# A change to a kernel

A Trainium2 kernel in raw Bass. Each change is traced through the code before it is run; then its result is given, and at the end why.

## The inputs

From the reference program:

~~~python
kernel_name = 'mk_perceiver_d1_seqx_r2_09b28c'
~~~

The reference program's inputs, by name, type and shape:

~~~text
x: float32 [8, 128, 512]
ctx_1024: float32 [8, 2048, 512]
L0_xattn_Wq: float32 [512, 512]
L0_xattn_Wk: float32 [512, 512]
L0_xattn_Wv: float32 [512, 512]
L0_xattn_Wo: float32 [512, 512]
L0_xattn_bo: float32 [512]
L0_attn_wq: float32 [512, 1024]
L0_attn_wk_down: float32 [512, 64]
L0_attn_wv_down: float32 [512, 64]
L0_attn_wk_up: float32 [32, 128]
L0_attn_wv_up: float32 [32, 128]
L0_attn_wo: float32 [1024, 512]
L0_ffn_Wg: float32 [512, 8]
L0_ffn_Wu: float32 [8, 512, 1024]
L0_ffn_Wd: float32 [8, 1024, 512]
L0_ffn_W1: float32 [512, 1024]
L0_ffn_W2: float32 [1024, 512]
~~~

## The kernel

This version passes the check below. Parts that the changes do not touch are left out, as marked.

~~~python
from contextlib import ExitStack
import concourse.bass as bass
from concourse import mybir
F32 = mybir.dt.float32
F32R = mybir.dt.float32r
U32 = mybir.dt.uint32
ALU = mybir.AluOpType
ACT = mybir.ActivationFunctionType
AX_X = mybir.AxisListType.X
P = 128
EPS = 1e-5
B, T, D = 8, 128, 512
# ... lines 13 to 16 left out
E, F = 8, 1024
MAX_TILES = B * T // P + (2 * B * T - E) // P + E
DC = D // P
# ... lines 20 to 25 left out
AHEAD = 1
CH = 8
def weight_chunk(up, down, i):
    if i < DC:
        return up[:, i, :]
    return down[:, 2 * (i - DC):2 * (i - DC) + 2, :].rearrange("p f n -> p (f n)")
def weight_source(up_ap, down_ap, i):
    if i < DC:
        return up_ap[i * P:(i + 1) * P, :]
    return down_ap[2 * (i - DC) * P:2 * (i - DC + 1) * P, :].rearrange("(f p) n -> p f n", p=P)
def raw_chunk(raw_u, raw_d, i):
    if i < DC:
        return raw_u[:, i, :]
    return raw_d[:, 2 * (i - DC):2 * (i - DC) + 2, :]
def cross_attention(nc, x_ap, ctx_ap, wq_ap, wk_ap, wv_ap, q_dram, o_dram, rows_dram):
    with ExitStack() as ctx:
        def sb(name, shape, dt):
            return ctx.enter_context(nc.sbuf_tensor(name, shape, dt))
        def sem(name):
            return ctx.enter_context(nc.semaphore(name))
        wk = sb("wk", [P, 2, DC, D], F32R)
        wv = sb("wv", [P, 2, DC, D], F32R)
# ... lines 48 to 51 left out
        vt = sb("vt", [P, MT, D], F32)
        qa = sb("qa", [P, XH, T], F32R)
        qb = sb("qb", [P, XH, T], F32R)
# ... lines 55 to 58 left out
        one = sb("one", [P, 1], F32)
        zero = sb("zero", [P, D], F32)
# ... lines 61 to 70 left out
        x_all = probs[:, :, :].rearrange("p a (b d) -> p (a b) d", d=D)
# ... lines 72 to 94 left out
        raw_in = [sem("raw_in0"), sem("raw_in1")]
        hi_done = sem("hi_done")
# ... lines 97 to 117 left out
        HT = HB * T
# ... lines 119 to 124 left out
        def _(sp):
            sp.dma_start(x_all[:, 0:HB], x_ap[0:HB].rearrange("b t d -> t b d")).then_inc(x_in[0], 16)
            sp.dma_start(wq, wq_ap.rearrange("(c p) n -> p c n", p=P)).then_inc(wq_in, 16)
            for n in range(NW):
                w_ap, c = (wk_ap, wv_ap)[n // 2], 2 * (n % 2)
                if n >= 2:
                    sp.wait_ge(split_done, n - 1)
                sp.dma_start(stage[:, n % 2], w_ap[c * P:(c + 2) * P, :].rearrange("(c p) n -> p c n", p=P)) \
                    .then_inc(raw_in[n % 2], 16)
            sp.wait_ge(zero_ok, 1)
            for n in range(B * T // P, MAX_TILES + 2):
                sp.dma_start(rows_dram[n], zero[:, :]).then_inc(zeroed, 16)
            with sp.Fori(0, B) as b:
                for k in range(LB):
                    sp.wait_ge(split_done, b * LB + (NW + k - 1))
                    sp.dma_start(stage[:, k % 2],
                                 ctx_ap[bass.ds(b, 1), k // 2, :, 2 * (k % 2):2 * (k % 2) + 2, :]
                                 .rearrange("o p c m -> (o p) c m")).then_inc(raw_in[k % 2], 16)
            sp.wait_ge(zeroed, 16 * (MAX_TILES + 2 - B * T // P))
        @block.gpsimd
        def _(pool):
            for count in (s_done, exp_done, pT_even, pT_odd, r_copied, on_done, o_stored):
                pool.sem_inc(count, AHEAD)
            pool.memset(zero[:, :], 0.0).then_inc(zero_ok, 1)
            pool.memset(one[:, :], 1.0).then_inc(ident_ok, 1)
# ... lines 150 to 152 left out
            pool.affine_select(out=ident[:, :], in_=ident[:, :], compare_op=ALU.not_equal, fill=1.0, base=0,
                               pattern=[[-1, P]], channel_multiplier=1).then_inc(ident_ok, 1)
            pool.wait_ge(ident_ok, 4)
            def split(hi, lo, slot, loads, before):
                pool.wait_ge(raw_in[slot], loads)
                nc.gpsimd.tensor_tensor(hi, stage[:, slot], one[:, 0:1].unsqueeze(2).broadcast_to([P, 2, QT]),
                                        ALU.mult).then_inc(hi_done, 1)
                pool.wait_ge(hi_done, before + 1)
                nc.gpsimd.tensor_tensor(lo, stage[:, slot], hi, ALU.subtract).then_inc(split_done, 1)
# ... lines 162 to 169 left out
            with pool.Fori(0, B) as b:
# ... lines 171 to 177 left out
        def _(pe):
# ... lines 179 to 203 left out
            with pe.Fori(0, B) as b:
                def scores(h):
                    for j in range(4):
                        if h == 0:
                            pe.wait_ge(k_lo, b * (NQ * PAIRS) + ((NQ - 1) * PAIRS + j + 1))
                        else:
                            pe.wait_ge(exp_done, AHEAD + b * (2 * XH) + (2 * (h - 1) + j // 2 + 1))
# ... lines 211 to 215 left out
                pe.wait_ge(exp_done, AHEAD + b * (2 * XH))
# ... lines 217 to 235 left out
                def transposes(h):
                    e = h % 2
                    for j in range(4):
                        if j % 2 == 0:
                            pe.wait_ge(exp_done, AHEAD + b * (2 * XH) + (2 * h + j // 2 + 1))
# ... lines 241 to 243 left out
                        elif n == 2:
                            pe.wait_ge(r_copied, b + AHEAD)
                        else:
                            h3, j3 = (n - 3) // 4, (n - 3) % 4
                            pe.wait_ge((pT_even, pT_odd)[h3 % 2], AHEAD + b * MT + (4 * (h3 // 2) + j3 + 1))
# ... lines 249 to 252 left out
                def values(p, part):
                    if p == 0 and part == 0:
                        pe.wait_ge(on_done, AHEAD + b)
                        pe.wait_ge(v_copied, (b + 1) * MT)
                    pe.wait_ge(pT_even, AHEAD + b * MT + (4 * p + 2 * (part + 1)))
                    pe.wait_ge(pT_odd, AHEAD + b * MT + (4 * p + 2 * (part + 1)))
# ... lines 259 to 284 left out
        def _(act):
            act.dma_start(x_all[:, HB:B], x_ap[HB:B].rearrange("b t d -> t b d")).then_inc(x_in[1], 16)
            act.sem_inc(proj_done, 2 * GQ)
# ... lines 288 to 299 left out
            with act.Fori(0, B) as b:
                act.wait_ge(s_done, AHEAD + b * (2 * XH))
                for w, dst in enumerate((qa, qb)):
                    d = dst[:, :, :].bitcast(F32).rearrange("p (h e) t -> p h e t", e=2)
                    for e in range(2):
                        for to in range(2):
                            act.dma_start(d[to * XD:(to + 1) * XD, :, e, :],
                                          q_dram[w, :, e * XD:(e + 1) * XD, bass.ds(b * T, T)]
# ... lines 308 to 336 left out
                act.wait_ge(on_done, AHEAD + b + 1)
                act.dma_start(o_dram[bass.ds(b, 1)].rearrange("o p h t -> (o p) h t"), on[:, :, :]) \
                    .then_inc(o_stored, 16)
            act.wait_ge(o_stored, AHEAD + 16 * B)
        @block.vector
        def _(dve):
            for half in range(2):
# ... lines 344 to 352 left out
                nc.vector.tensor_scalar(rstd[:, half * HB:(half + 1) * HB], mv[:, half * HB:(half + 1) * HB, 1], EPS,
                                        None, ALU.add).then_inc(bn_done, 1)
            for n in range(B):
                if n % HB == 0:
                    dve.wait_ge(rstd_done, n // HB + 1)
                nc.vector.tensor_scalar(x_all[:, n, :], x_all[:, n, :], mv[:, n, 0:1], rstd[:, n:n + 1],
                                        ALU.subtract, ALU.mult).then_inc(xn_done, 1)
# ... lines 360 to 364 left out
            for half in range(2):
                for i in range(HB):
# ... lines 367 to 370 left out
                    nc.vector.tensor_copy(xnT[:, :, i * T:(i + 1) * T], ps_t[:, n % 2, :, :]).then_inc(xT_copied, 1)
                for p in range(PAIRS):
                    q_low(half * PAIRS + p)
            with dve.Fori(0, B) as b:
# ... lines 375 to 382 left out
                def maxes(h):
                    for j in range(2):
                        dve.wait_ge(s_done, AHEAD + b * (2 * XH) + (2 * h + j + 1))
# ... lines 386 to 388 left out
                    nc.vector.tensor_scalar(nmax[:, h:h + 1], smax[:, h, 0:1], smax[:, h, 1:2], -X_SCALE,
                                            ALU.max, ALU.mult).then_inc(nmax_done, 1)
# ... lines 391 to 398 left out
                dve.wait_ge(exp_done, AHEAD + (b + 1) * (2 * XH))
                nc.vector.tensor_tensor(rtot[:, :], rsum[:, :, 0], rsum[:, :, 1], ALU.add).then_inc(sum_done, 1)
# ... lines 401 to 405 left out
                dve.wait_ge(o_stored, AHEAD + b * 16)
                dve.wait_ge(r_done, b + 1)
                nc.vector.tensor_copy(on[:, :, :], ps_r).then_inc(r_copied, 1)
                dve.wait_ge(r_copied, b + (AHEAD + 1))
                nc.vector.tensor_tensor(on[:, :, :], ps_o[:, :, :], on[:, :, :], ALU.mult).then_inc(on_done, 1)
def self_attention(nc, x_ap, bo_ap, wxo_ap, wq_ap, wkd_ap, wvd_ap, wku_ap, wvu_ap, wo_ap, wg_ap, up_ap, down_ap,
                   o_dram, rows_dram, x2, xn3, logits, raw_u, raw_d, hu, hd, raw_in, hi_done, one):
    with ExitStack() as ctx:
        def sb(name, shape, dt=F32):
            return ctx.enter_context(nc.sbuf_tensor(name, shape, dt))
        def sem(name):
            return ctx.enter_context(nc.semaphore(name))
        HB = B // 2
        RL = REP * LAT
        wxo = sb("wxo", [P, PAIRS, D])
        wq = sb("wq2", [P, DC, SH * SD])
        wo = sb("wo2", [P, SH, D])
# ... lines 423 to 427 left out
        wqlT = sb("wqlT", [P, SKV, D])
        wql = sb("wql", [P, DC, SKV, RL])
        wol = sb("wol", [P, SKV, D])
        wg = sb("wg", [P, DC, E])
        bo = sb("bo", [P, D])
# ... lines 433 to 437 left out
        hold = sb("hold", [P, 1])
        o_in = sb("o_in", [P, B, PAIRS, P])
        xnT = sb("xnT", [P, B, DC, T])
        qlT = sb("qlT", [P, SKV, B * T])
        vl = sb("vl", [P, B, SKV * LAT])
        sm = sb("sm", [P, 2, SKV, REP, T])
        pT = sb("pT2", [P, SKV, REP, T])
        uT = sb("uT", [P, SKV, T])
# ... lines 446 to 453 left out
        wqT = qlT[:, :, :].rearrange("p g (a n) -> p (g a) n", n=D)
# ... lines 455 to 513 left out
        def copy(ins, name):
            ins.then_inc(copied[PLACE[name][0]], 1)
# ... lines 516 to 522 left out
        consts = sem("consts")
# ... lines 524 to 540 left out
        def _(sp):
            sp.dma_start(wxo[:, :, :], wxo_ap.rearrange("(c p) n -> p c n", p=P)).then_inc(wxo_in, 16)
            sp.dma_start(bo[:, :], bo_ap.rearrange("(a n) -> a n", a=1).broadcast_to([P, D])).then_inc(bo_in, 16)
            for i, ap in enumerate((wku_ap, wvu_ap)):
                sp.dma_start(wup[:, i, :], ap).then_inc(wup_in, 16)
            sp.dma_start(wq[:, :, :], wq_ap.rearrange("(c p) n -> p c n", p=P)).then_inc(wq_in, 16)
            for w, ap in ((wkd, wkd_ap), (wvd, wvd_ap)):
                sp.dma_start(w[:, :, :], ap.rearrange("(c p) n -> p c n", p=P)).then_inc(wkv_in, 16)
            sp.dma_start(wo[:, :, :], wo_ap.rearrange("(c p) n -> p c n", p=P)).then_inc(wo_in, 16)
            sp.dma_start(wg[:, :, :], wg_ap.rearrange("(c p) n -> p c n", p=P)).then_inc(wg_in, 16)
            for i in range(CH):
                sp.dma_start(raw_chunk(raw_u, raw_d, i), weight_source(up_ap[0], down_ap[0], i)) \
                    .then_inc(raw_in[i], 16)
            sp.wait_ge(xn_done, 2 * B)
            sp.dma_start(rows_dram[0:B].rearrange("s t d -> t s d"), xn3[:, :, :]).then_inc(xn3_stored, 16)
            sp.wait_ge(xn3_stored, 16)
            for i in range(CH):
                sp.wait_ge(raw_in[i], 16)
        @block.gpsimd
        def _(pool):
            pool.memset(mhalf[:, :], -0.5).then_inc(consts, 1)
            pool.memset(ident[:, :], 0.0).then_inc(consts, 1)
            pool.memset(mask[:, :], 0.0).then_inc(consts, 1)
            pool.memset(one[:, :], 1.0).then_inc(one_set, 1)
            pool.wait_ge(consts, 3)
            pool.affine_select(out=ident[:, :], in_=ident[:, :], compare_op=ALU.not_equal, fill=1.0, base=0,
                               pattern=[[-1, P]], channel_multiplier=1).then_inc(consts, 1)
            pool.affine_select(out=mask[:, :], in_=mask[:, :], compare_op=ALU.is_ge, fill=-(2.0 ** 100), base=0,
                               pattern=[[-1, P]], channel_multiplier=1).then_inc(consts, 1)
            pool.wait_ge(bo_in, 16)
            pool.wait_ge(x_got, 16)
            for s in range(B):
                nc.gpsimd.tensor_tensor(x2[:, s, :], x2[:, s, :], bo[:, :], ALU.add).then_inc(xb_done, 1)
# ... lines 574 to 578 left out
            for s in range(B):
# ... lines 580 to 583 left out
                pool.wait_ge(raw_in[s], 16)
                nc.gpsimd.tensor_tensor(weight_chunk(hu, hd, s), weight_chunk(raw_u, raw_d, s),
                                        one[:, 0:1].broadcast_to([P, F]), ALU.mult).then_inc(hi_done, 1)
        @block.tensor
        def _(pe):
# ... lines 589 to 601 left out
            def turn_norm(name, s, wait):
                await_empty(pe, name)
                pe.wait_ge(xn_done, wait)
                transpose_all(name, [xn3[:, s, c * P:(c + 1) * P] for c in range(DC)])
# ... lines 606 to 656 left out
            def scores(s):
                half = s // HB
                for g in range(SKV):
# ... lines 660 to 665 left out
                    fill(nc.tensor.matmul(bank(name), qlT[:, g, s * T:(s + 1) * T], kl[:, s % HB, g, :],
                                          start=False, stop=True), name)
            def attend(s):
# ... lines 669 to 674 left out
                for g in range(SKV):
                    await_copied(pe, f"pT{s}{g}")
                    for r in range(REP):
                        mm = nc.tensor.matmul(bank(f"u{s}")[r * LAT:(r + 1) * LAT, g * T:(g + 1) * T],
# ... lines 679 to 685 left out
            def gate(s):
                await_empty(pe, f"lg{s}")
                await_copied(pe, f"x3T{s}")
                fill(accumulate(bank(f"lg{s}")[:, 0:E], [(x3T[:, s % 2, c, :], wg[:, c, :]) for c in range(DC)]),
# ... lines 690 to 693 left out
            pe.wait_ge(consts, 5)
# ... lines 695 to 747 left out
        def _(act):
# ... lines 749 to 758 left out
            def spread_keys(half, g):
                name = f"kl{half}{g}"
                await_filled(act, name)
                for r in range(REP):
                    rows = slice(r * LAT, (r + 1) * LAT)
                    ins = nc.scalar.activation(kl[rows, :, g, r * T:(r + 1) * T],
                                               bank(name)[rows, :].rearrange("p (s t) -> p s t", s=HB), ACT.Copy)
                copy(ins, name)
            def exps(s):
                par = s % 2
                for g in range(SKV):
                    act.wait_ge(nmx_done, s * SKV + (g + 1))
                    for r in range(REP):
                        ins = nc.scalar.activation(sm[:, par, g, r, :], bank(f"sc{s}{g}")[:, r * T:(r + 1) * T],
                                                   ACT.Exp, bias=nmx[:, par, g, r:r + 1], scale=S_SCALE,
                                                   accum_out=sums[:, par, g, r:r + 1])
                    copy(ins, f"sc{s}{g}")
            for n, (a, b) in enumerate(((0, 1), (1, 2), (2, B))):
                act.dma_start(o_in[:, a:b], o_dram[a:b].rearrange("s p h t -> p s h t")).then_inc(o_got[n], 16)
                if n == 0:
                    act.dma_start(x2[:, :, :], x_ap.rearrange("s t d -> t s d")).then_inc(x_got, 16)
            act.wait_ge(consts, 5)
# ... lines 781 to 805 left out
            for g in range(SKV):
                take(f"ql0{g}", qlT[:, g, 0:HB * T])
            exps(0)
            exps(1)
            for s in range(B):
# ... lines 811 to 813 left out
                if s == 2:
                    for g in range(SKV):
                        take(f"ql1{g}", qlT[:, g, HB * T:B * T])
# ... lines 817 to 826 left out
        def _(dve):
            steps = [0]
            def link(ins):
                steps[0] += 1
                ins.then_inc(dve_step, 1)
                dve.wait_ge(dve_step, steps[0])
# ... lines 833 to 842 left out
            def add(name, s):
                par = s % 2
                await_filled(dve, name)
                copy(nc.vector.tensor_tensor(x2[:, s, :], bank(name), x2[:, s, :], ALU.add), name)
                await_copied(dve, name)
                nc.vector.memset(hold[:, :], 0.0)
                link(nc.vector.bn_stats(stats[:, par, :], x2[:, s, :]))
                nc.vector.memset(hold[:, :], 0.0)
                link(nc.vector.bn_aggr(mv[:, par, :], stats[:, par, :]))
                nc.vector.tensor_scalar(rstd[:, par, :], mv[:, par, 1:2], EPS, None, ALU.add).then_inc(var_done, 1)
            def norm(s, n):
                par = s % 2
                dve.wait_ge(rstd_done, n + 1)
                nc.vector.tensor_scalar(xn3[:, s, :], x2[:, s, :], mv[:, par, 0:1], rstd[:, par, :], ALU.subtract,
                                        ALU.mult).then_inc(xn_done, 1)
            def maxes(s):
                par = s % 2
                for g in range(SKV):
                    await_filled(dve, f"sc{s}{g}")
                    link(nc.vector.tensor_reduce(mx[:, par, g, :], bank(f"sc{s}{g}")
                                                 .rearrange("p (r t) -> p r t", r=REP), AX_X, ALU.max))
                    nc.vector.tensor_scalar(nmx[:, par, g, :], mx[:, par, g, :], -S_SCALE, None, ALU.mult) \
                        .then_inc(nmx_done, 1)
            def normalise(s):
                par = s % 2
                for g in range(SKV):
                    await_copied(dve, f"sc{s}{g}")
                    link(nc.vector.reciprocal(inv[:, par, g, :], sums[:, par, g, :]))
                    t = sm[:, par, g]
                    nc.vector.tensor_tensor(t, t, inv[:, par, g, :].unsqueeze(2).broadcast_to([P, REP, T]),
                                            ALU.mult).then_inc(p_done, 1)
            for s in range(B):
                dve.wait_ge(xb_done, s + 1)
                add(f"out{s}", s)
                if s:
                    norm(s - 1, s - 1)
            norm(B - 1, B - 1)
            maxes(0)
            maxes(1)
            normalise(0)
            for s in range(B):
                take(f"pT{s}1", pT[:, 1])
                take(f"u{s}", uT[:, :, :])
                if s + 1 < B:
                    normalise(s + 1)
                add(f"wo{s}", s)
                if s == 2:
                    norm(s, B + s)
                if s + 2 < B:
                    maxes(s + 2)
                if s != 2:
                    norm(s, B + s)
                if s >= HB:
                    await_filled(dve, f"lg{s - HB}")
                    copy(nc.vector.tensor_copy(logits[:, s - HB, :], bank(f"lg{s - HB}")[:, 0:E]), f"lg{s - HB}")
# ... lines 898 to 904 stand in the diff
        def sem(name):
            return ctx.enter_context(nc.semaphore(name))
        FC = F // P
        NT = B * T // P
        NH = F // 512
        hu = [hu0, sb("hu1", [P, DC, F], F32R)]
        hd = [hd0, sb("hd1", [P, FC, D], F32R)]
        lu = [sb(f"lu{i}", [P, DC, F], F32R) for i in range(2)]
        ld = [sb(f"ld{i}", [P, FC, D], F32R) for i in range(2)]
        ident = sb("ident3", [P, P])
        before = sb("before", [P, P])
        ones = sb("ones3", [P, P])
        row = sb("row", [P, D])
        rowT_h = sb("rowT_h", [P, DC, P], F32R)
        rowT_l = sb("rowT_l", [P, DC, P], F32R)
        g = sb("g", [P, NH, 512])
# ... lines 921 to 928 stand in the diff
        lmax = sb("lmax", [P, NT])
        den = sb("den", [P, NT])
        rden = sb("rden3", [P, NT])
        top = sb("top", [P, NT, 8])
        index = sb("index", [P, NT, 8], U32)
        index_f = sb("index_f", [P, NT, 2])
        weight = sb("weight", [P, NT, 2])
        hit = sb("hit", [P, 2, NT, E])
        both = sb("both", [P, NT, E])
        rank = sb("rank", [P, NT, E])
        earlier = sb("earlier", [P, NT + 1, E])
        full = sb("full", [P, E, NT - 1])
        n_tiles = sb("n_tiles", [P, E])
        first = sb("first", [P, E + 1])
        first_i = sb("first_i", [P, E + 1], U32)
        slot = sb("slot", [P, 2, NT])
        slot_i = sb("slot_i", [P, 2, NT], U32)
        up_ps = ctx.enter_context(nc.psum_tensor("up_ps", [P, NH, 512], F32))
        gT_ps = ctx.enter_context(nc.psum_tensor("gT_ps", [P, NH, 4, P], F32))
        down_ps = ctx.enter_context(nc.psum_tensor("down_ps", [P, D], F32))
        rowT_ps = ctx.enter_context(nc.psum_tensor("rowT_ps", [P, DC, P], F32))
        rank_ps = ctx.enter_context(nc.psum_tensor("rank_ps", [P, NT, E], F32, ))
        total_ps = ctx.enter_context(nc.psum_tensor("total_ps", [P, 512], F32))
        consts = sem("consts3")
        route = sem("route")
        e_done = sem("e_done")
        hits_done = sem("hits_done")
        counted = sem("counted")
        slots_done = sem("slots_done")
        firsts_done = sem("firsts_done")
        rows_sent = sem("rows_sent")
        row_in = sem("row_in")
        rowT_done = sem("rowT_done")
        rowTh_done = sem("rowTh_done")
        rowTl_done = sem("rowTl_done")
        up_done = sem("up_done")
        gelu_done = sem("gelu_done")
        gT_done = sem("gT_done")
        gTh_done = sem("gTh_done")
        gTl_done = sem("gTl_done")
# ... lines 969 to 977 stand in the diff
            lo = eng.value_load(first_i[0:1, bass.ds(e, 1)], min_val=NT, max_val=MAX_TILES)
            hi = eng.value_load(first_i[0:1, bass.ds(e + 1, 1)], min_val=NT + 1, max_val=MAX_TILES)
            return lo, hi
        @block.sync
        def _(sp):
            def load_raw(s):
                for i in range(CH):
# ... lines 985 to 1017 stand in the diff
                    pool.indirect_dma_start(
# ... lines 1019 to 1038 stand in the diff
                pe.wait_ge(row_in, n * 16 + 16)
                pe.wait_ge(rowTh_done, n + AHEAD)
                pe.wait_ge(rowTl_done, n + AHEAD)
                for c in range(DC):
                    mm = nc.tensor.transpose(rowT_ps[:, c, :], row[:, c * P:(c + 1) * P], ident[:, :])
                mm.then_inc(rowT_done, 1)
            def turn_hidden(t, n):
                pe.wait_ge(gelu_done, t * 2 + (n + 1))
                pe.wait_ge(gTl_done, t * 2 + (n + 2 * AHEAD - 1))
                for i in range(4):
                    mm = nc.tensor.transpose(gT_ps[:, n, i, :], g[:, n, i * P:(i + 1) * P], ident[:, :])
                mm.then_inc(gT_done, 1)
            def tile(t, par, chunks):
                wu, wd, ru, rd = hu[par], hd[par], lu[par], ld[par]
                pe.wait_ge(hi_done, chunks + DC)
                for n in range(NH):
                    cols = slice(n * 512, (n + 1) * 512)
                    if n == 0:
                        pe.wait_ge(rowTh_done, t + (AHEAD + 1))
                    for c in range(DC):
                        nc.tensor.matmul(up_ps[:, n, :], rowT_h[:, c, :], wu[:, c, cols], start=(c == 0), stop=False)
                    if n == 0:
                        pe.wait_ge(rowTl_done, t + (AHEAD + 1))
                    for c in range(DC):
                        nc.tensor.matmul(up_ps[:, n, :], rowT_l[:, c, :], wu[:, c, cols], start=False, stop=False)
                for n in range(NH):
                    cols = slice(n * 512, (n + 1) * 512)
                    for c in range(DC):
                        if n == 0:
                            pe.wait_ge(lo_done, chunks + (c + 1))
                        mm = nc.tensor.matmul(up_ps[:, n, :], rowT_h[:, c, :], ru[:, c, cols], start=False,
                                              stop=(c == DC - 1))
                    mm.then_inc(up_done, 1)
                turn_hidden(t, 0)
                turn(t + 1)
                turn_hidden(t, 1)
                pe.wait_ge(hi_done, chunks + CH)
                pe.wait_ge(y_copied, t + AHEAD)
                for f in range(FC):
                    if f % 4 == 0:
                        pe.wait_ge(gTh_done, t * 2 + (f // 4 + 1))
                    nc.tensor.matmul(down_ps[:, :], gT_h[:, f, :], wd[:, f, :], start=(f == 0), stop=False)
                for f in range(FC):
                    if f % 4 == 0:
                        pe.wait_ge(gTl_done, t * 2 + (f // 4 + 2 * AHEAD + 1))
                    nc.tensor.matmul(down_ps[:, :], gT_l[:, f, :], wd[:, f, :], start=False, stop=False)
                for f in range(FC):
                    if f % 2 == 0:
# ... lines 1087 to 1093 stand in the diff
            pe.wait_ge(hits_done, 1)
            nc.tensor.matmul(rank_ps[:, :, :], before[:, :], both[:, :, :], start=True, stop=True)
            nc.tensor.matmul(total_ps[:, 0:NT * E], ones[:, :], both[:, :, :], start=True, stop=True) \
                .then_inc(counted, 1)
            with pe.Fori(2, NT) as t:
                tile(t, 0, 0)
            pe.wait_ge(firsts_done, 1)
            with pe.Fori(0, E // 2) as j:
                for k in range(2):
                    with pe.Fori(*bounds(pe, j * 2 + k)) as t:
                        tile(t, 1 - k, j * (2 * CH) + CH * (k + 1))
        @block.scalar
        def _(act):
            def load_row(n):
                act.dma_start(row[:, :], rows_dram[bass.ds(n, 1)].rearrange("o p d -> (o p) d")).then_inc(row_in, 16)
# ... lines 1109 to 1117 stand in the diff
                    if i == DC and first is not None:
                        act.wait_ge(down_done, first)
                    nc.scalar.activation(weight_chunk(hu[s % 2], hd[s % 2], i), weight_chunk(raw_u, raw_d, i), ACT.Copy) \
                        .then_inc(hi_done, 1)
            def tile(t, before_load=None):
                for n in range(NH):
                    act.wait_ge(up_done, t * 2 + (n + 1))
                    nc.scalar.activation(g[:, n, :], up_ps[:, n, :], ACT.Gelu).then_inc(gelu_done, 1)
                for n in range(NH):
                    act.wait_ge(gT_done, t * 2 + (n + 1))
                    nc.scalar.activation(gT_h[:, 4 * n:4 * n + 4, :], gT_ps[:, n], ACT.Copy).then_inc(gTh_done, 1)
                round_row(t + 1)
                if before_load:
                    before_load()
                load_row(t + 2)
            act.sem_inc(rowTh_done, AHEAD)
            act.dma_start(row[:, :], rows_dram[0]).then_inc(row_in, 16)
            round_row(0)
            load_row(1)
            act.wait_ge(route, 2)
            nc.scalar.activation(probs[:, :, :], probs[:, :, :], ACT.Exp).then_inc(e_done, 1)
            for t in range(2):
                tile(t)
            round_weights(1, None)
            with act.Fori(2, NT - 2) as t:
                tile(t)
            tile(NT - 2, lambda: act.wait_ge(rows_sent, 16 * 2 * NT))
            tile(NT - 1)
            act.wait_ge(firsts_done, 1)
            for e in range(E):
# ... lines 1148 to 1156 stand in the diff
            def link(ins):
                steps[0] += 1
                ins.then_inc(route, 1)
                dve.wait_ge(route, steps[0])
            def row_rest(n):
                dve.wait_ge(rowTh_done, n + (AHEAD + 1))
                nc.vector.tensor_tensor(rowT_l[:, :, :], rowT_ps[:, :, :], rowT_h[:, :, :], ALU.subtract) \
                    .then_inc(rowTl_done, 1)
            def hidden_rest(t):
                for n in range(NH):
                    dve.wait_ge(gTh_done, t * 2 + (n + 1))
                    nc.vector.tensor_tensor(gT_l[:, 4 * n:4 * n + 4, :], gT_ps[:, n], gT_h[:, 4 * n:4 * n + 4, :],
                                            ALU.subtract).then_inc(gTl_done, 1)
            def add_shared(t):
                dve.wait_ge(down_done, t + 1)
                x2t = x2[:, bass.ds(t, 1), :].rearrange("p o d -> p (o d)")
                nc.vector.tensor_tensor(x2t, down_ps[:, :], x2t, ALU.add).then_inc(y_copied, 1)
            def spread(ap):
                return ap.unsqueeze(2).broadcast_to([P, NT, E])
            dve.sem_inc(rowTl_done, AHEAD)
            dve.sem_inc(gTl_done, 2 * AHEAD)
            dve.sem_inc(y_copied, AHEAD)
# ... lines 1179 to 1185 stand in the diff
                                        weight_chunk(hu[0], hd[0], i), ALU.subtract).then_inc(lo_done, 1)
            hidden_rest(0)
            row_rest(1)
            add_shared(0)
            dve.wait_ge(e_done, 1)
            link(nc.vector.tensor_reduce(den[:, :], probs[:, :, :], AX_X, ALU.add))
            link(nc.vector.reciprocal(rden[:, :], den[:, :]))
            link(nc.vector.tensor_tensor(probs[:, :, :], probs[:, :, :], spread(rden[:, :]), ALU.mult))
            for t in range(NT):
                last = nc.vector.max(top[:, t, :], probs[:, t, :])
            link(last)
            for t in range(NT):
# ... lines 1198 to 1204 stand in the diff
            nc.vector.tensor_tensor(both[:, :, :], hit[:, 0], hit[:, 1], ALU.add).then_inc(hits_done, 1)
            link(nc.vector.tensor_tensor(den[:, :], top[:, :, 0], top[:, :, 1], ALU.add))
# ... lines 1207 to 1212 stand in the diff
            row_rest(2)
            add_shared(1)
            dve.wait_ge(counted, 1)
            for t in range(NT):
                link(nc.vector.tensor_tensor(earlier[:, t + 1, :], total_ps[:, t * E:(t + 1) * E], earlier[:, t, :],
                                             ALU.add))
            link(nc.vector.tensor_tensor(full[:, :, :], earlier[:, NT, :].unsqueeze(2).broadcast_to([P, E, NT - 1]),
                                         thr[:, :].unsqueeze(1).broadcast_to([P, E, NT - 1]), ALU.is_gt))
            link(nc.vector.tensor_reduce(n_tiles[:, :], full[:, :, :], AX_X, ALU.add))
            for e in range(E):
                link(nc.vector.tensor_scalar(first[:, e + 1:e + 2], n_tiles[:, e:e + 1], first[:, e:e + 1], 1.0,
                                             ALU.add, ALU.add))
            nc.vector.tensor_copy(first_i[:, :], first[:, :]).then_inc(firsts_done, 1)
            link(nc.vector.tensor_tensor(rank[:, :, :], rank_ps[:, :, :], earlier[:, 0:NT, :], ALU.add))
            link(nc.vector.scalar_tensor_tensor(out=rank[:, :, :], in0=first[:, 0:E].unsqueeze(1)
                                                .broadcast_to([P, NT, E]), scalar=float(P), in1=rank[:, :, :],
                                                op0=ALU.mult, op1=ALU.add))
            for k in range(2):
                link(nc.vector.tensor_tensor(hit[:, k], hit[:, k], rank[:, :, :], ALU.mult))
                link(nc.vector.tensor_reduce(slot[:, k, :], hit[:, k], AX_X, ALU.add))
            nc.vector.tensor_copy(slot_i[:, :, :], slot[:, :, :]).then_inc(slots_done, 1)
            with dve.Fori(2, NT) as t:
                hidden_rest(t)
                row_rest(t + 1)
                add_shared(t)
            dve.wait_ge(firsts_done, 1)
            with dve.Fori(0, E) as e:
                with dve.Fori(*bounds(dve, e)) as t:
# ... lines 1241 to 1258 stand in the diff
        x2 = ctx.enter_context(nc.sbuf_tensor("x2", [P, B, D], F32))
        xn3 = ctx.enter_context(nc.sbuf_tensor("xn3", [P, B, D], F32))
        logits = ctx.enter_context(nc.sbuf_tensor("logits", [P, B, E], F32))
        raw_u = ctx.enter_context(nc.sbuf_tensor("raw_u", [P, DC, F], F32))
        raw_d = ctx.enter_context(nc.sbuf_tensor("raw_d", [P, F // P, D], F32))
        hu = ctx.enter_context(nc.sbuf_tensor("hu0", [P, DC, F], F32R))
        hd = ctx.enter_context(nc.sbuf_tensor("hd0", [P, F // P, D], F32R))
        one = ctx.enter_context(nc.sbuf_tensor("one2", [P, 1], F32))
        raw_in = [ctx.enter_context(nc.semaphore(f"raw_in_w{i}")) for i in range(CH)]
# ... lines 1268 to 1274 stand in the diff
    from concourse import mybir as _mybir
    from concourse.bass_utils import run_bass_kernel_spmd as _run
    a = {k: _np.asarray(v) for k, v in inputs.items()}
    ctx_t = a["ctx_1024"].reshape(B, NQ, QT, DC, P).transpose(0, 1, 4, 3, 2)
    laid = [
        ("x", a["x"]), ("ctx", ctx_t), ("xq", a["L0_xattn_Wq"]), ("xk", a["L0_xattn_Wk"]),
        ("xv", a["L0_xattn_Wv"]), ("xo", a["L0_xattn_Wo"]), ("xbo", a["L0_xattn_bo"]),
        ("sq", a["L0_attn_wq"]), ("skd", a["L0_attn_wk_down"]), ("svd", a["L0_attn_wv_down"]),
        ("sku", a["L0_attn_wk_up"]), ("svu", a["L0_attn_wv_up"]), ("so", a["L0_attn_wo"]),
        ("gate", a["L0_ffn_Wg"]),
        ("up", _np.concatenate([a["L0_ffn_W1"][None], a["L0_ffn_Wu"]])),
        ("down", _np.concatenate([a["L0_ffn_W2"][None], a["L0_ffn_Wd"]])),
    ]
    nc = _bacc.Bacc("TRN2", target_bir_lowering=False, num_devices=1, dynamic_dma_scratch_size=4096)
    arrays, args = {}, []
    for name, v in laid:
        v = _np.ascontiguousarray(v)
        arrays[f"in_{name}_dram"] = v
        args.append(nc.dram_tensor(f"in_{name}_dram", v.shape, _mybir.dt.from_np(v.dtype), kind="ExternalInput").ap())
    args.append(nc.dram_tensor("out_0_dram", (B, T, D), _mybir.dt.float32, kind="ExternalOutput").ap())
    perceiver_block(nc, *args)
    r = _run(nc, [arrays], core_ids=[0])
    return r.results[0]["out_0_dram"]
~~~

## The check

Each version is built for the chip and then run in the instruction-level simulator with its race detector on. The run must end, and the outputs must be finite and agree with the reference within bounds. A version can fail by a data race, a semaphore race, a deadlock, NaN or inf, wrong values, a read of memory that it has not written, or a refusal by the build. The simulator fills memory that was never written with NaN and refuses most reads of bytes that still belong to an earlier tile. The race detector takes semaphore waits and drains, with what follows from them, as order. Queue order serves between TensorE's matmuls and transposes, except in the row-tile case below; on another engine it does not order a compute instruction's write after an earlier compute instruction's read, whatever the distance. It also counts as data races, when nothing orders them, two engines on one PSUM bank and 32-partition quadrant, reads included; two matmuls from different row tiles of one tiling mode into one bank and quadrant; and two Pool instructions in which different Q7 cores both read or both write the same 16 partitions, the cores being counted from each operand's start partition. A wait on an engine's compute instruction covers its earlier compute instructions. Most reads of SBUF or PSUM bytes last written under another tensor's name are refused, padding included.

## Change 1, to the kernel above

~~~diff
--- before.py
+++ after.py
@@ -898,7 +898,7 @@
             for s in range(4, B):
                 await_filled(dve, f"lg{s}")
                 copy(nc.vector.tensor_copy(logits[:, s, :], bank(f"lg{s}")[:, 0:E]), f"lg{s}")
-def experts(nc, up_ap, down_ap, out_ap, rows_dram, x2, xn3, logits, raw_u, raw_d, hu0, hd0, raw_in, hi_done, one):
+def experts(nc, up_ap, down_ap, out_ap, rows_dram, meta_dram, x2, xn3, logits, raw_u, raw_d, hu0, hd0, raw_in, hi_done, one):
     with ExitStack() as ctx:
         def sb(name, shape, dt=F32):
             return ctx.enter_context(nc.sbuf_tensor(name, shape, dt))
@@ -921,8 +921,12 @@
         gT_h = sb("gT_h", [P, FC, P], F32R)
         gT_l = sb("gT_l", [P, FC, P], F32R)
         y = sb("y", [P, D])
-        picked = [xn3, raw_u[:, :, :].rearrange("p c (h d) -> p (c h) d", d=D)]
+        token = sb("token", [P, NT])
+        tags = sb("tags", [P, 2, NT, 2])
+        pad = sb("pad", [P, MAX_TILES, 2])
         hold = sb("hold3", [P, 1])
+        target = sb("target", [P, 1], U32)
+        tag = sb("tag", [P, MAX_TILES + 1, 2])
         iota = sb("iota", [P, E])
         thr = sb("thr", [P, NT - 1])
         probs = sb("probs3", [P, NT, E])
@@ -969,9 +973,10 @@
         down_done = sem("down_done")
         lo_done = sem("lo_done")
         y_copied = sem("y_copied")
-        y_stored = sem("y_stored")
-        got = [sem(f"got{t}") for t in range(NT)]
-        mixed = sem("mixed")
+        tags_set = sem("tags_set")
+        padded = sem("padded")
+        tags_in = sem("tags_in")
+        added = sem("added")
         out_stored = sem("out_stored")
         block = ctx.enter_context(nc.Block())
         def bounds(eng, e):
@@ -985,33 +990,53 @@
                     sp.wait_ge(lo_done, CH * (s - 1) + i + 1)
                     sp.dma_start(raw_chunk(raw_u, raw_d, i), weight_source(up_ap[s], down_ap[s], i)) \
                         .then_inc(raw_in[i], 16)
-            for s in range(1, E + 1):
+            def store_out(t):
+                sp.wait_ge(y_copied, t + (AHEAD + 1))
+                sp.dma_start(out_ap[t], x2[:, t, :]).then_inc(out_stored, 16)
+            sp.wait_ge(tags_set, 1)
+            sp.dma_start(meta_dram.rearrange("(p r) w -> p r w", p=P), pad[:, :, :]).then_inc(padded, 16)
+            load_raw(1)
+            for t in range(NT - 2):
+                store_out(t)
+            load_raw(2)
+            for t in range(NT - 2, NT):
+                store_out(t)
+            sp.wait_ge(added, 16 * 2 * NT)
+            sp.dma_start(tag[:, 0:MAX_TILES, :], meta_dram.rearrange("(r p) w -> p r w", p=P)).then_inc(tags_in, 16)
+            for s in range(3, E + 1):
                 load_raw(s)
-            for t in range(NT):
-                sp.wait_ge(mixed, 2 * (t + 1))
-                sp.dma_start(out_ap[t], x2[:, t, :]).then_inc(out_stored, 16)
             sp.wait_ge(out_stored, 16 * NT)
         @block.gpsimd
         def _(pool):
-            pool.sem_inc(y_stored, 16 * (NT - 1))
             pool.memset(ident[:, :], 0.0).then_inc(consts, 1)
             pool.memset(before[:, :], 0.0).then_inc(consts, 1)
             pool.memset(ones[:, :], 1.0).then_inc(consts, 1)
             pool.memset(hold[:, :], 0.0).then_inc(consts, 1)
+            pool.iota(token[:, :], pattern=[[P, NT]], base=0, channel_multiplier=1,
+                      allow_small_or_imprecise_dtypes=True).then_inc(consts, 1)
             pool.iota(iota[:, :], pattern=[[1, E]], base=0, channel_multiplier=0,
                       allow_small_or_imprecise_dtypes=True).then_inc(consts, 1)
             pool.iota(thr[:, :], pattern=[[P, NT - 1]], base=P, channel_multiplier=0,
                       allow_small_or_imprecise_dtypes=True).then_inc(consts, 1)
-            pool.wait_ge(consts, 6)
+            pool.wait_ge(consts, 7)
             pool.affine_select(out=ident[:, :], in_=ident[:, :], compare_op=ALU.not_equal, fill=1.0, base=0,
                                pattern=[[-1, P]], channel_multiplier=1).then_inc(consts, 1)
             pool.affine_select(out=before[:, :], in_=before[:, :], compare_op=ALU.is_ge, fill=1.0, base=0,
                                pattern=[[-1, P]], channel_multiplier=1).then_inc(consts, 1)
-            def weights_rest(s):
-                for i in range(CH):
+            def weights_rest(s, chunks):
+                for i in chunks:
                     pool.wait_ge(hi_done, s * CH + (i + 1))
                     nc.gpsimd.tensor_tensor(weight_chunk(lu[s % 2], ld[s % 2], i), weight_chunk(raw_u, raw_d, i),
                                             weight_chunk(hu[s % 2], hd[s % 2], i), ALU.subtract).then_inc(lo_done, 1)
+            def add_rows(t):
+                pool.wait_ge(y_copied, t + (AHEAD + 1))
+                nc.gpsimd.tensor_tensor(hold[:, :], hold[:, :], hold[:, :], ALU.add)
+                pool.indirect_dma_start(
+                    out=out_ap.rearrange("b t d -> (b t) d"),
+                    out_offset=bass.IndirectOffsetOnAxis(
+                        ap=target[:, :], axis=0),
+                    in_=y[:, :], in_offset=None, bounds_check=B * T - 1, oob_is_err=False,
+                    compute_op=ALU.add).then_inc(added, 16)
             pool.wait_ge(slots_done, 1)
             for t in range(NT):
                 for k in range(2):
@@ -1019,20 +1044,31 @@
                         out=rows_dram.rearrange("n p d -> (n p) d"),
                         out_offset=bass.IndirectOffsetOnAxis(ap=slot_i[:, k, t:t + 1], axis=0),
                         in_=xn3[:, t, :], in_offset=None).then_inc(rows_sent, 16)
-            for s in range(1, E + 1):
-                weights_rest(s)
-            pool.wait_ge(lo_done, CH * (E + 1))
-            pool.wait_ge(rows_sent, 16 * 2 * NT)
-            end = pool.value_load(first_i[0:1, E:E + 1], min_val=NT, max_val=MAX_TILES)
-            pool.wait_ge(row_in, end * 16 + 32)
-            pool.wait_ge(y_stored, end * 16)
-            nc.gpsimd.tensor_tensor(hold[:, :], hold[:, :], hold[:, :], ALU.add)
+            weights_rest(1, range(CH))
+            pool.wait_ge(tags_set, 2)
+            pool.wait_ge(padded, 16)
             for t in range(NT):
                 for k in range(2):
                     pool.indirect_dma_start(
-                        out=picked[k][:, t, :], out_offset=None,
-                        in_=rows_dram.rearrange("n p d -> (n p) d"),
-                        in_offset=bass.IndirectOffsetOnAxis(ap=slot_i[:, k, t:t + 1], axis=0)).then_inc(got[t], 16)
+                        out=meta_dram, out_offset=bass.IndirectOffsetOnAxis(ap=slot_i[:, k, t:t + 1], axis=0),
+                        in_=tags[:, k, t, :], in_offset=None).then_inc(added, 16)
+            pool.wait_ge(firsts_done, 1)
+            pool.wait_ge(tags_in, 16)
+            pool.wait_ge(out_stored, 16 * NT)
+            for e in range(E):
+                lo, hi = bounds(pool, e)
+                if e + 2 <= E:
+                    weights_rest(e + 2, range(DC))
+                add_rows(lo)
+                if e + 2 <= E:
+                    weights_rest(e + 2, range(DC, CH))
+                with pool.Fori(lo + 1, hi) as t:
+                    add_rows(t)
+            end = pool.value_load(first_i[0:1, E:E + 1], min_val=NT, max_val=MAX_TILES)
+            pool.wait_ge(row_in, end * 16 + 32)
+            pool.wait_ge(rows_sent, 16 * 2 * NT)
+            pool.wait_ge(added, end * 16 + NT * 16)
+            nc.gpsimd.tensor_tensor(hold[:, :], hold[:, :], hold[:, :], ALU.add)
         @block.tensor
         def _(pe):
             def turn(n):
@@ -1087,7 +1123,7 @@
                         pe.wait_ge(lo_done, chunks + (DC + f // 2 + 1))
                     mm = nc.tensor.matmul(down_ps[:, :], gT_h[:, f, :], rd[:, f, :], start=False, stop=(f == FC - 1))
                 mm.then_inc(down_done, 1)
-            pe.wait_ge(consts, 8)
+            pe.wait_ge(consts, 9)
             turn(0)
             tile(0, 0, 0)
             tile(1, 0, 0)
@@ -1109,9 +1145,6 @@
             def round_row(n):
                 act.wait_ge(rowT_done, n + 1)
                 nc.scalar.activation(rowT_h[:, :, :], rowT_ps[:, :, :], ACT.Copy).then_inc(rowTh_done, 1)
-            def store(t):
-                act.wait_ge(y_copied, t + (AHEAD + 1))
-                act.dma_start(rows_dram[bass.ds(t, 1)].rearrange("o p d -> (o p) d"), y[:, :]).then_inc(y_stored, 16)
             def round_weights(s, first):
                 for i in range(CH):
                     act.wait_ge(raw_in[i], 16 * (s + 1))
@@ -1148,9 +1181,7 @@
                 if e + 2 <= E:
                     round_weights(e + 2, act.value_load(first_i[0:1, e:e + 1], min_val=NT, max_val=MAX_TILES))
                 with act.Fori(*bounds(act, e)) as t:
-                    store(t - 1)
                     tile(t)
-            store(act.value_load(first_i[0:1, E:E + 1], min_val=NT, max_val=MAX_TILES) - 1)
         @block.vector
         def _(dve):
             steps = [0]
@@ -1179,7 +1210,8 @@
             row_rest(0)
             link(nc.vector.tensor_reduce(lmax[:, :], logits[:, :, :], AX_X, ALU.max))
             link(nc.vector.tensor_tensor(probs[:, :, :], logits[:, :, :], spread(lmax[:, :]), ALU.subtract))
-            nc.vector.memset(y[:, :], 0.0)
+            nc.vector.memset(pad[:, :, 1:2], 0.0)
+            nc.vector.memset(pad[:, :, 0:1].bitcast(U32), B * T).then_inc(tags_set, 1)
             for i in range(CH):
                 dve.wait_ge(hi_done, i + 1)
                 nc.vector.tensor_tensor(weight_chunk(lu[0], ld[0], i), weight_chunk(raw_u, raw_d, i),
@@ -1198,7 +1230,7 @@
                 last = nc.vector.max_index(index[:, t, :], top[:, t, :], probs[:, t, :])
             link(last)
             link(nc.vector.tensor_copy(index_f[:, :, :], index[:, :, 0:2]))
-            dve.wait_ge(consts, 8)
+            dve.wait_ge(consts, 9)
             for k in range(2):
                 link(nc.vector.tensor_tensor(hit[:, k], iota[:, :].unsqueeze(1).broadcast_to([P, NT, E]),
                                              index_f[:, :, k:k + 1].broadcast_to([P, NT, E]), ALU.is_equal))
@@ -1207,6 +1239,10 @@
             link(nc.vector.reciprocal(rden[:, :], den[:, :]))
             link(nc.vector.tensor_tensor(weight[:, :, :], top[:, :, 0:2], rden[:, :].unsqueeze(2)
                                          .broadcast_to([P, NT, 2]), ALU.mult))
+            for k in range(2):
+                link(nc.vector.tensor_copy(tags[:, k, :, 0].bitcast(U32), token[:, :]))
+                ins = nc.vector.tensor_copy(tags[:, k, :, 1], weight[:, :, k])
+            ins.then_inc(tags_set, 1)
             link(nc.vector.memset(earlier[:, 0, :], 0.0))
             link(nc.vector.memset(first[:, 0:1], float(NT)))
             hidden_rest(1)
@@ -1241,18 +1277,15 @@
                     hidden_rest(t)
                     row_rest(t + 1)
                     dve.wait_ge(down_done, t + 1)
-                    dve.wait_ge(y_stored, t * 16)
-                    nc.vector.tensor_copy(y[:, :], down_ps[:, :]).then_inc(y_copied, 1)
-            for t in range(NT):
-                dve.wait_ge(got[t], 32)
-                for k in range(2):
-                    nc.vector.scalar_tensor_tensor(out=x2[:, t, :], in0=picked[k][:, t, :], scalar=weight[:, t, k:k + 1],
-                                                   in1=x2[:, t, :], op0=ALU.mult, op1=ALU.add).then_inc(mixed, 1)
-                    if k == 0:
-                        dve.wait_ge(mixed, 2 * t + 1)
+                    dve.wait_ge(added, t * 16 + NT * 16)
+                    dve.wait_ge(tags_in, 16)
+                    nc.vector.tensor_copy(target[:, :], tag[:, bass.ds(t, 1), 0:1].rearrange("p o w -> p (o w)").bitcast(U32))
+                    nc.vector.tensor_scalar(y[:, :], down_ps[:, :], tag[:, bass.ds(t, 1), 1:2].rearrange("p o w -> p (o w)"),
+                                            None, ALU.mult).then_inc(y_copied, 1)
 def perceiver_block(nc, x, ctx_t, xq, xk, xv, xo, xbo, sq, skd, svd, sku, svu, so, gate, up, down, out):
     q_dram = nc.dram_tensor("q_scratch", (2, PAIRS, P, B * T), F32, kind="Internal").ap()
     o_dram = nc.dram_tensor("o_scratch", (B, P, PAIRS, T), F32, kind="Internal").ap()
+    meta_dram = nc.dram_tensor("meta_scratch", (MAX_TILES * P, 2), F32, kind="Internal").ap()
     rows_dram = nc.dram_tensor("rows_scratch", (MAX_TILES + 2, P, D), F32, kind="Internal").ap()
     cross_attention(nc, x, ctx_t, xq, xk, xv, q_dram, o_dram, rows_dram)
     with ExitStack() as ctx:
@@ -1268,7 +1301,7 @@
         hi_done = ctx.enter_context(nc.semaphore("hi_done_w"))
         self_attention(nc, x, xbo, xo, sq, skd, svd, sku, svu, so, gate, up, down, o_dram, rows_dram,
                        x2, xn3, logits, raw_u, raw_d, hu, hd, raw_in, hi_done, one)
-        experts(nc, up, down, out, rows_dram, x2, xn3, logits, raw_u, raw_d, hu, hd, raw_in, hi_done, one)
+        experts(nc, up, down, out, rows_dram, meta_dram, x2, xn3, logits, raw_u, raw_d, hu, hd, raw_in, hi_done, one)
 def kernel(**inputs):
     import numpy as _np
     import concourse.bacc as _bacc
~~~

### Trace

1. The hunks in order.
   - `experts` gains `meta_dram`.
   - SBUF: `picked` goes; `token`, `tags`, `pad`, `target` and `tag` come.
   - Semaphores: `y_stored`, `got`, `mixed` go; `tags_set`, `padded`, `tags_in`, `added` come.
   - SP: pad store, `store_out` placed between weight loads, tag load.
   - Pool: a seventh constant, split `weights_rest`, `add_rows` (accumulating scatter of `y` into `out_ap`), tag scatters, a loop over experts.
   - PE and DVE wait for `consts` 9.
   - ACT loses `store`.
   - DVE fills `pad` and `tags`. Its tail becomes a copy of `target` and a scaled `y`.
   - `meta_dram` is (MAX_TILES*P, 2), with MAX_TILES = 8 + 15 + 8 = 31.

2. Constants. Four memsets and three iotas give 7, and two affine_selects give 9. Pool waits for 7, PE and DVE for 9, so `token` and `hold` are ready before use.

3. SBUF space in bytes.
   - raw, hi and lo weights are 163840, and x2 and xn3 are 32768, together 196608.
   - rowT_h, rowT_l, row, g, gT_h, gT_l and y are 20480; the three P x P constants are 1536.
   - The small tensors sum to about 3084, so the old total is about 221708.
   - The new names add 32 + 128 + 248 + 4 + 256 = 668, giving 222376.
   - With `dynamic_dma_scratch_size=4096`, 229376 - 4096 = 225280. It fits, with room for padding of small tensors.

4. Who writes the tag data?
   - `pad` has its weight column set to 0 and its index column to 1024. The second memset carries `tags_set` 1 and covers the first. SP then stores all 3968 rows, since "(p r) w" has r = 31.
   - `token` is p + 128t, matching row (t, p) of `out_ap`. `tags[:, k, :, 0]` is converted to U32, and column 1 takes `weight`, which was linked just before. The last copy raises `tags_set` to 2 and covers both k.
   - Pool scatters after `tags_set` 2, `padded` 16 and the earlier `slots_done` wait. Slots are distinct, so the sixteen scatters touch different rows, below 31*128.
   - SP waits for `added` 16*2*8 = 256, the full total, then reads "(r p) w". Thus `tag[p, r]` is slot r*128+p. Column 31 of `tag` is unwritten, but t stays below `end`, at most 31, so it is never read.

5. Can the wait for 256 be met by other increments? `add_rows` runs only after `tags_in` 16, which follows SP's wait. DVE at t=8 waits for 8*16+128 = 256. At t=9 it waits for 272, after one add; at a middle t=20 it waits for 448 = 256 + 12*16. The final Pool wait is end*16+128 = 256 + 16(end-8). All counts are complete totals.

6. Are two accumulates ever in flight together? The Trainium skill's DMA page warns that an accumulate reads and writes later, and that repeated destinations lose additions.
   - `add_rows(t)` waits for `y_copied` t+2. DVE raises that only after `added` shows `add_rows(t-1)` complete, so the adds are serial.
   - One tile belongs to one expert and a token's two experts differ, so indices in one DMA are unique, apart from 1024, which `bounds_check=B * T - 1, oob_is_err=False` drops.
   - `y` and `target` are overwritten only after that same wait. The `y` instruction's increment covers the earlier `target` copy.

7. Accumulate against the base value. `store_out(t)` waits for `y_copied` t+2, and `add_shared(t)` makes it exactly t+2 from the head start of 1. Pool waits for `out_stored` 128, all eight stores, before any add. Thus each add lands on a written row.

8. `y_copied` after the shared tiles is 9. Tile 8 makes it 10, which `add_rows(8)` waits for. PE's down at tile 8 waits for 9. These agree.

9. Deadlock around start. SP does load 1, stores 0 to 5, load 2, stores 6 and 7. Load 2 needs `lo_done` 9 to 16 from Pool's `weights_rest(1)`. That needs `slots_done`, set after tile 1 on DVE, and ACT's `round_weights(1)`, also after tile 1. Neither needs a later store. The tag scatters do not need SP beyond `padded` and load 1. No cycle.

10. Deadlock in the expert loop.
   - At e, Pool's first half of `weights_rest(e+2)` needs ACT chunks 0 to 3, which need no `down_done`. Their raw loads need `lo_done` of s=e+1, given in Pool's iteration e-1.
   - ACT's chunk DC waits for `down_done` lo_e. PE's tile lo_e-1 needs `y_copied` of lo_e-2, hence the add of lo_e-3, which sits in Pool iteration e-1 or before.
   - The second half of iteration e-1 follows `add_rows(lo_{e-1})`, whose tile has weights s=e already complete. So raw loads for e+2, chunks 4 to 7, arrive.
   - At e=0, load 2 is already queued; at e=1, load 3 follows the tag load. At e=7, no weights remain and only adds run. No cycle appears.

11. Zero trips of `pool.Fori(lo + 1, hi)`: `first[e+1]` adds at least 1, so `add_rows(lo)` is always due. An expert with one tile makes the loop empty. How `Fori` treats an empty range is not printed. With 2048 assignments over 8 experts the average is 256 rows, and 128 or fewer would be unusual.

12. Removed waits. ACT's `store` waited for `y_copied`. Does ACT lose protection? `gT_h` is rewritten after `gT_done`, a PE instruction behind the previous down matmuls. `row` is reloaded after `rowT_done`. `hd` still waits for `down_done`. Pool's `lo_done` 72 guarded only `picked[1]`, now gone. `rows_dram` no longer receives `y`.

13. New Pool reads and writes of `hold`. Each `add_rows` does hold+hold in place with no increment. Is hold at t+1 ordered after hold at t? Between them Pool issues the indirect DMA t, DVE waits for its `added`, raises `y_copied`, and Pool waits for that. The GPSIMD queue is strict FIFO, and a wait on an engine's instruction covers earlier ones. If the DMA counts as Pool's instruction, the chain closes; this is the least certain link. Between different cores there is no crossing, since every operand starts at partition 0.

14. Operands. Pool uses only SBUF operands and SWDGE, which the skill's DMA page requires for accumulation. The `tensor_scalar` reads one PSUM tensor with a [P,1] F32 scalar, legal. Padded rows of `rows_dram` were zeroed, so `y` is finite there.

15. Weighing. No certain fault stands. The riskiest new access is the accumulate into `out_ap`, closed by `dve.wait_ge(added, t * 16 + NT * 16)` together with `pool.wait_ge(out_stored, 16 * NT)`. What remains is a possible race on `hold` and an empty `Fori`. The forecast is a pass.

Verdict before the run: it passes the check (chance of passing: 73 in 100).

### Result

The version failed with a data race.

~~~text
RaceCondition: Single-core race (core 0)
READ(hold3) without proper synchronization with prior op WRITE(hold3) which is Pool instruction #241, but this READ is only synchronized with Pool instructions through #220.
Prior Instruction I-3579 :  PL TensorTensor wait:S[y_copied]>=R[Pool_tmp_3576] out=[dt.float32@hold3_set:[[1, 128], [1, 1]]] in=[dt.float32@hold3_set:[[1, 128], [1, 1]], dt.float32@hold3_set:[[1, 128], [1, 1]]] op=AluOpType.add 
Current Instruction I-3601 :  PL TensorTensor wait:S[y_copied]>=R[Pool_tmp_3598] out=[dt.float32@hold3_set:[[1, 128], [1, 1]]] in=[dt.float32@hold3_set:[[1, 128], [1, 1]], dt.float32@hold3_set:[[1, 128], [1, 1]]] op=AluOpType.add 
~~~

## Trying a fix

Step 13 names this link. Pool #241 is the `hold` add of one `add_rows`, and I-3601 reads `hold3` in another, ordered only through #220. `added` proves the DMA, not the add. Each add needs its own count, awaited before the next one and before the closing add.

~~~diff
--- before.py
+++ after.py
@@ -978,4 +978,5 @@
         tags_in = sem("tags_in")
         added = sem("added")
+        held = sem("held")
         out_stored = sem("out_stored")
         block = ctx.enter_context(nc.Block())
@@ -1011,4 +1012,5 @@
             pool.memset(ident[:, :], 0.0).then_inc(consts, 1)
             pool.memset(before[:, :], 0.0).then_inc(consts, 1)
+            pool.sem_inc(held, NT + AHEAD)
             pool.memset(ones[:, :], 1.0).then_inc(consts, 1)
             pool.memset(hold[:, :], 0.0).then_inc(consts, 1)
@@ -1030,6 +1032,7 @@
                                             weight_chunk(hu[s % 2], hd[s % 2], i), ALU.subtract).then_inc(lo_done, 1)
             def add_rows(t):
+                pool.wait_ge(held, t + AHEAD)
                 pool.wait_ge(y_copied, t + (AHEAD + 1))
-                nc.gpsimd.tensor_tensor(hold[:, :], hold[:, :], hold[:, :], ALU.add)
+                nc.gpsimd.tensor_tensor(hold[:, :], hold[:, :], hold[:, :], ALU.add).then_inc(held, 1)
                 pool.indirect_dma_start(
                     out=out_ap.rearrange("b t d -> (b t) d"),
@@ -1069,4 +1072,5 @@
             pool.wait_ge(rows_sent, 16 * 2 * NT)
             pool.wait_ge(added, end * 16 + NT * 16)
+            pool.wait_ge(held, end + AHEAD)
             nc.gpsimd.tensor_tensor(hold[:, :], hold[:, :], hold[:, :], ALU.add)
         @block.tensor
~~~

`held` starts at NT + AHEAD = 9, which tile 8 awaits. Each add raises it by one, so tile t finds t + 1, and the closing add finds end + 1. Every later access to `hold` then follows the previous write. One semaphore is added where the change freed more than it took, and SBUF is unchanged. The remaining risk is a second fault in the accumulating scatters or the `tag` path that the first race hid. Chance of passing: 76 in 100.

The patched version passed the check.

The run confirms that one count on the `hold` add, awaited before each later access, removes the race; the patched version was not run on a chip. The patch cures the fault. It gives up only overlap between successive `hold` adds, which the chain through `y_copied` already kept apart in issue. The wait could also stand right after the add, before `indirect_dma_start`, but then it must ask for `t + (AHEAD + 1)`, since `t + AHEAD` is already reached before that add; that form was not run. The wait before the closing add was not tested alone.

## Why change 1 failed

A DMA's completion count certifies that transfer and nothing of a Pool compute instruction issued before it that Pool had neither waited for nor drained. The rule comes from the message: with the whole chain through `added` and `y_copied` in place, the read still counted as unordered. Before the change the `hold` add ran once, after `pool.wait_ge(consts, 6)` had covered the memset, so nothing rewrote the column before a read.

A chip would likely be unharmed (not run). All values are 0 + 0 and reach no output. The Trainium skill's GPSIMD page keeps each core on its own partitions, and its TensorE page calls the queue strict FIFO per Q7.

The trace in hindsight. Step 13 reached the right line and closed it wrongly. It took "The GPSIMD queue is strict FIFO" and "If the DMA counts as Pool's instruction, the chain closes" as enough. The first is no order for the detector, which takes waits and drains. The second was left as a condition. The printed code could have settled it: `.then_inc(added, 16)` stands on `indirect_dma_start`, and the `hold` add carries no increment.

Step 15 then listed "a possible race on `hold`" yet forecast a pass. Its other named doubt, an empty `Fori`, stands in the patched version too, which passed. The byte sums and the `added` and `y_copied` counts recount correctly.

To carry over. When a Pool instruction that ran once is moved into a repeated helper, check its reads against its own previous write. The completion count of a DMA issued after it does not show that write done, unless Pool waited for the write or drained before issuing the DMA.
